# A change to a kernel

A Trainium2 kernel in Tile for eight cores. Each change is traced through the code before it is run; then its result is given, and at the end why.

## The reference

~~~python
import numpy as np
import jax
import jax.numpy as jnp
def _softmax(x, axis=-1):
    return jax.nn.softmax(x, axis=axis)
def _gelu(x):
    return jax.nn.gelu(x, approximate=True)
def _silu(x):
    return jax.nn.silu(x)
def _sigmoid(x):
    return jax.nn.sigmoid(x)
def _layernorm(x, axis=-1, eps=1e-05):
    m = jnp.mean(x, axis=axis, keepdims=True)
    v = jnp.var(x, axis=axis, keepdims=True)
    return (x - m) / jnp.sqrt(v + eps)
def _scatter_add(tgt, idx, src, axis=0):
    return tgt.at[idx].add(src)
def _segment_sum(src, seg, n):
    return jax.ops.segment_sum(src, seg, n)
kernel_name = 'mk_seq_preln_d1_jaxref_r4_24ad5a'
def setup_float32(seed: int=0):
    np.random.seed(seed)
    _w = jnp.asarray
    def _L0_attn_setup():
        import jax, jax.numpy as jnp
        import numpy as np
        import math
        DIM = 256
        NUM_HEADS = 16
        HEAD_DIM = DIM // NUM_HEADS
        MAX_BIAS = 8.0
        SCALE = HEAD_DIM ** (-0.5)
        def _alibi_slopes(n):
            def pow2(n):
                start = 2.0 ** (-2.0 ** (-(math.log2(n) - 3)))
                return [start * start ** i for i in range(n)]
            if math.log2(n).is_integer():
                return pow2(n)
            c = 2 ** math.floor(math.log2(n))
            return pow2(c) + _alibi_slopes(2 * c)[0::2][:n - c]
        def _rotate_half(t):
            t1, t2 = jnp.split(t, 2, axis=-1)
            return jnp.concatenate([-t2, t1], axis=-1)
        key = jax.random.key(0)
        k1, k2, k3, k4 = jax.random.split(key, 4)
        B, N, C = (2, 512, DIM)
        x = jax.random.normal(k1, (B, N, C), dtype=jnp.float32)
        qkv_w = jax.random.normal(k2, (3 * C, C), dtype=jnp.float32) * C ** (-0.5)
        proj_w = jax.random.normal(k3, (C, C), dtype=jnp.float32) * C ** (-0.5)
        proj_b = jax.random.normal(k4, (C,), dtype=jnp.float32) * 0.01
        slopes = jnp.asarray(np.array(_alibi_slopes(NUM_HEADS), dtype=np.float32))
        return {'x': x, 'qkv_w': qkv_w, 'proj_w': proj_w, 'proj_b': proj_b, 'slopes': slopes}
    _L0_attn_in = _L0_attn_setup()
    def _L0_ffn_setup():
        import jax, jax.numpy as jnp
        import numpy as np
        key = jax.random.key(0)
        k1, k2, k3, k4, k5 = jax.random.split(key, 5)
        d_in, d_out, r = (256, 256, 32)
        x = jax.random.normal(k1, (8, 2048, d_in), dtype=jnp.float32)
        W = jax.random.normal(k2, (d_out, d_in), dtype=jnp.float32) * (1.0 / np.sqrt(d_in))
        b = jax.random.normal(k3, (d_out,), dtype=jnp.float32) * 0.01
        V_r = jax.random.normal(k4, (d_in, r), dtype=jnp.float32) * (1.0 / np.sqrt(d_in))
        C = jax.random.normal(k5, (d_out, r), dtype=jnp.float32) * (1.0 / np.sqrt(r))
        return {'x': x, 'W': W, 'b': b, 'V_r': V_r, 'C': C}
    _L0_ffn_in = _L0_ffn_setup()
    _d = {'L0_attn_x': _L0_attn_in['x'], 'L0_attn_qkv_w': _L0_attn_in['qkv_w'], 'L0_attn_proj_w': _L0_attn_in['proj_w'], 'L0_attn_proj_b': _L0_attn_in['proj_b'], 'L0_attn_slopes': _L0_attn_in['slopes'], 'L0_ffn_W': _L0_ffn_in['W'], 'L0_ffn_b': _L0_ffn_in['b'], 'L0_ffn_V_r': _L0_ffn_in['V_r'], 'L0_ffn_C': _L0_ffn_in['C']}
    _x0 = _d['L0_attn_x']
    _d['L0_attn_x'] = jax.random.normal(jax.random.fold_in(jax.random.key(0), 1), (32, 512, 256), dtype=_x0.dtype)
    del _x0
    return _d
def reference_float32(L0_attn_x, L0_attn_qkv_w, L0_attn_proj_w, L0_attn_proj_b, L0_attn_slopes, L0_ffn_W, L0_ffn_b, L0_ffn_V_r, L0_ffn_C):
    def _L0_attn_ref(x, qkv_w, proj_w, proj_b, slopes):
        import jax, jax.numpy as jnp
        import numpy as np
        import math
        DIM = 256
        NUM_HEADS = 16
        HEAD_DIM = DIM // NUM_HEADS
        MAX_BIAS = 8.0
        SCALE = HEAD_DIM ** (-0.5)
        def _alibi_slopes(n):
            def pow2(n):
                start = 2.0 ** (-2.0 ** (-(math.log2(n) - 3)))
                return [start * start ** i for i in range(n)]
            if math.log2(n).is_integer():
                return pow2(n)
            c = 2 ** math.floor(math.log2(n))
            return pow2(c) + _alibi_slopes(2 * c)[0::2][:n - c]
        def _rotate_half(t):
            t1, t2 = jnp.split(t, 2, axis=-1)
            return jnp.concatenate([-t2, t1], axis=-1)
        B, N, C = x.shape
        H, D = (NUM_HEADS, HEAD_DIM)
        qkv = (x @ qkv_w.T).reshape(B, N, 3, H, D).transpose(2, 0, 3, 1, 4)
        q, k, v = (qkv[0], qkv[1], qkv[2])
        inv_freq = 1.0 / 10000.0 ** (jnp.arange(0, D, 2, dtype=jnp.float32) / D)
        freqs = jnp.arange(N, dtype=jnp.float32)[:, None] * inv_freq[None, :]
        sin = jnp.tile(jnp.sin(freqs), (1, 2))
        cos = jnp.tile(jnp.cos(freqs), (1, 2))
        q = q * cos + _rotate_half(q) * sin
        k = k * cos + _rotate_half(k) * sin
        attn = jnp.einsum('bhqd,bhkd->bhqk', q, k) * SCALE
        pos = jnp.arange(N, dtype=jnp.float32)
        diff = pos[None, :] - pos[:, None]
        diff = jnp.where(diff > 0, 0.0, diff)
        alibi = diff[None, :, :] * slopes[:, None, None] * MAX_BIAS
        attn = attn + alibi[None]
        w = jax.nn.softmax(attn, axis=-1)
        out = jnp.einsum('bhqk,bhkd->bhqd', w, v)
        out = out.transpose(0, 2, 1, 3).reshape(B, N, C)
        return out @ proj_w.T + proj_b
    def _L0_ffn_ref(x, W, b, V_r, C):
        import jax, jax.numpy as jnp
        import numpy as np
        base = jnp.einsum('bsd,od->bso', x, W) + b
        correction = jnp.einsum('bsr,or->bso', jnp.einsum('bsd,dr->bsr', x, V_r), C)
        return base + correction
    x = L0_attn_x
    x = x + _L0_attn_ref(_layernorm(x, axis=-1), L0_attn_qkv_w, L0_attn_proj_w, L0_attn_proj_b, L0_attn_slopes)
    x = x + _L0_ffn_ref(_layernorm(x, axis=-1), L0_ffn_W, L0_ffn_b, L0_ffn_V_r, L0_ffn_C)
    return x
_drawn_inputs = setup_float32
def setup_float32(seed=0):
    import zlib
    import numpy as np
    out = dict(_drawn_inputs(seed))
    spreads = {}
    factors = {'L0_attn_proj_b': 6.307, 'L0_ffn_b': 8.0}
    for name, (base, spread) in spreads.items():
        noise = np.random.default_rng([zlib.crc32(name.encode()), seed]).standard_normal(out[name].shape)
        drawn = base * np.exp(spread * noise) if base else spread * noise
        out[name] = jnp.asarray(drawn.astype(out[name].dtype))
    for name, factor in factors.items():
        out[name] = (out[name] * factor).astype(out[name].dtype)
    return out
def setup_inputs():
    return {k: jnp.asarray(v).astype(jnp.bfloat16) for k, v in setup_float32(0).items()}
def reference(**inputs):
    out = reference_float32(**{k: v.astype(jnp.float32) for k, v in inputs.items()})
    return jax.tree.map(lambda v: v.astype(jnp.bfloat16), out)
~~~

## The kernel

This version passes the check below.

~~~python
import numpy as np
import ml_dtypes
from contextlib import ExitStack
import concourse.bass as bass
import concourse.tile as tile
from concourse import mybir
F32 = mybir.dt.float32
BF16 = mybir.dt.bfloat16
ALU = mybir.AluOpType
ACTF = mybir.ActivationFunctionType
ET = mybir.EngineType
NB = 4
H = 16
D = 16
C = 256
S = 512
NBLK = 4
G = 4
P = 128
RING = 48
EPS = 1e-5
NU = NB * G * 16
NT = (NU + 2) // 3
def input_shard_spec():
    return {"L0_attn_x": (("core_a", "core_b", "hbm"), None, None)}
def _trig_table():
    inv_freq = 1.0 / 10000.0 ** (np.arange(0, D, 2, dtype=np.float32) / D)
    freqs = np.arange(S, dtype=np.float32)[:, None] * inv_freq[None, :].astype(np.float32)
    cos = np.tile(np.cos(freqs), (1, 2))
    sin = np.sin(freqs)
    trig = np.concatenate([cos, -sin, sin], axis=1).astype(np.float32)
    trig = trig.reshape(NBLK, P, 32).transpose(1, 0, 2).reshape(P, -1)
    k = np.arange(P, dtype=np.float32)
    m = np.minimum(k[:, None] - k[None, :], 0.0)
    return np.ascontiguousarray(np.concatenate([trig, m], axis=1).astype(np.float32))
def _feature_table():
    tok = np.arange(S)
    qb = tok // P
    rel = (tok % P).astype(np.float32)
    f = np.zeros((S, 2, 32), np.float32)
    for kb in range(3):
        after = (qb > kb).astype(np.float32)
        here = (qb == kb).astype(np.float32)
        f[:, 0, 16 + kb] = -after
        f[:, 1, 16 + kb] = here * (P - rel)
        f[:, 0, 19 + kb] = -after * rel
        f[:, 1, 19 + kb] = here
        f[:, 0, 22 + kb] = -after * P * (qb - kb - 1)
        f[:, 1, 22 + kb] = here
    t = np.broadcast_to(f.reshape(NBLK, P, 2, 1, 32), (NBLK, P, 2, 4, 32))
    t = t.transpose(1, 0, 2, 3, 4).reshape(P, -1)
    return np.ascontiguousarray(t).astype(ml_dtypes.bfloat16)
def kernel(tc: tile.TileContext, ins: dict, outs: list) -> None:
    nc = tc.nc
    with ExitStack() as es:
        _build(tc, nc, ins, outs[0], es)
def _build(tc, nc, ins, out_d, es):
    x_d = ins["L0_attn_x"]
    groups = [list(range(8))]
    cpool = es.enter_context(tc.tile_pool(name="const", bufs=1))
    xpool = es.enter_context(tc.tile_pool(name="xp", bufs=3))
    wpool = es.enter_context(tc.tile_pool(name="work", bufs=2))
    spool = es.enter_context(tc.tile_pool(name="spsum", bufs=2, space=bass.MemoryType.PSUM))
    mpool = es.enter_context(tc.tile_pool(name="mpsum", bufs=2, space=bass.MemoryType.PSUM))
    ident_d = nc.inline_tensor(np.eye(P, dtype=np.float32).astype(ml_dtypes.bfloat16), name="ident_c")
    trig_d = nc.inline_tensor(_trig_table(), name="trig_c")
    feat_d = nc.inline_tensor(_feature_table(), name="feat_c")
    x_t = {}
    def load_x(b):
        x_t[b] = xpool.tile([P, NBLK, C], BF16, name="x_t")
        nc.sync.dma_start(out=x_t[b][:], in_=x_d[b].rearrange("(k p) c -> p k c", p=P))
    load_x(0)
    ident = cpool.tile([P, P], BF16, name="ident")
    nc.scalar.dma_start(out=ident[:], in_=ident_d[:])
    wq_nat = cpool.tile([P, 6, C], BF16, name="wq_nat")
    wq_v = ins["L0_attn_qkv_w"].rearrange("(j p) c -> p j c", p=P)
    nc.scalar.dma_start(out=wq_nat[:], in_=wq_v)
    trig = cpool.tile([P, NBLK * 32 + P], F32, name="trig")
    nc.sync.dma_start(out=trig[:], in_=trig_d[:])
    sl = cpool.tile([P, H], BF16, name="sl")
    nc.sync.dma_start(out=sl[:], in_=ins["L0_attn_slopes"][:].partition_broadcast(P))
    qk_tok = []
    for g in range(G):
        t = cpool.tile([P, NBLK, 2, 4, 32], BF16, name=f"qk_tok{g}")
        nc.sync.dma_start(out=t[:].rearrange("p a b c d -> p (a b c d)"), in_=feat_d[:])
        qk_tok.append(t)
    pw_nat = cpool.tile([P, 2, C], BF16, name="pw_nat")
    nc.sync.dma_start(out=pw_nat[:], in_=ins["L0_attn_proj_w"].rearrange("(j p) c -> p j c", p=P))
    fw_nat = cpool.tile([P, 2, C], BF16, name="fw_nat")
    nc.sync.dma_start(out=fw_nat[:], in_=ins["L0_ffn_W"].rearrange("(j p) c -> p j c", p=P))
    vc_nat = cpool.tile([P, 2, 2, 32], BF16, name="vc_nat")
    nc.sync.dma_start(out=vc_nat[:, 0], in_=ins["L0_ffn_V_r"].rearrange("(j p) r -> p j r", p=P))
    nc.sync.dma_start(out=vc_nat[:, 1], in_=ins["L0_ffn_C"].rearrange("(j p) r -> p j r", p=P))
    brow = cpool.tile([P, 2, C], BF16, name="brow")
    one0 = cpool.tile([P, P], BF16, name="one0")
    neghalf = cpool.tile([P, NBLK], F32, name="neghalf")
    nc.gpsimd.memset(neghalf[:], -0.5)
    v_aug = [cpool.tile([P, NBLK, H, 32], BF16, name=f"v_aug{i}") for i in range(2)]
    p_ring = cpool.tile([P, RING, S], BF16, name="p_ring")
    e_t = cpool.tile([P, H, P], BF16, name="e_t")
    a_t = cpool.tile([P, H], F32, name="a_t")
    a4 = cpool.tile([P, H], BF16, name="a4")
    wT = cpool.tile([P, 2, 3 * C], BF16, name="wT")
    pT = cpool.tile([P, 2, C], BF16, name="pT")
    fT = cpool.tile([P, 2, C], BF16, name="fT")
    warm = cpool.tile([P, 1], F32, name="warm")
    tv = trig[:, 0 : NBLK * 32].rearrange("p (k t) -> p k t", k=NBLK)
    mtab = trig[:, NBLK * 32 : NBLK * 32 + P]
    def bank_bf(w=1024):
        return mpool.tile([P, w], BF16, name="ps_bf", tag="m")
    def bank_f():
        return mpool.tile([P, 512], F32, name="ps_f", tag="m")
    lnt = {}
    def ln_stats(key, src):
        st = wpool.tile([P, NBLK, 6], F32, name="st")
        mv = wpool.tile([P, NBLK, 2], F32, name="mv")
        ve = wpool.tile([P, NBLK], F32, name="ve")
        rs = wpool.tile([P, NBLK], F32, name="rs")
        n = src.shape[1]
        for k in range(n):
            nc.vector.bn_stats(out=st[:, k, :], in_=src[:, k, :])
        for k in range(n):
            nc.vector.bn_aggr(out=mv[:, k, :], in_=st[:, k, :])
        nc.vector.tensor_scalar(out=ve[:, 0:n], in0=mv[:, 0:n, 1], scalar1=EPS, scalar2=None, op0=ALU.add)
        nc.gpsimd.tensor_tensor(out=rs[:, 0:n], in0=ve[:, 0:n], in1=neghalf[:, 0:n], op=ALU.pow)
        lnt[key] = (mv, rs)
    def ln_norm(key, src, dst):
        mv, rs = lnt.pop(key)
        for k in range(src.shape[1]):
            nc.vector.tensor_scalar(out=dst[:, k, :], in0=src[:, k, :], scalar1=mv[:, k, 0:1],
                                    scalar2=rs[:, k : k + 1], op0=ALU.subtract, op1=ALU.mult)
    def transpose_tok(src, dst):
        n = src.shape[1]
        ps = bank_bf()
        for k in range(n):
            for cc in range(2):
                o = (cc * n + k) * P
                nc.tensor.transpose(ps[:, o : o + P], src[:, k, cc * P : (cc + 1) * P], ident[:])
        nc.vector.tensor_copy(dst[:], ps[:, 0 : 2 * n * P].rearrange("p (a b) -> p a b", a=2))
    xn_t, xT, qkT, o_tok = {}, {}, {}, {}
    def A1_stats(b):
        ln_stats(("x", b), x_t[b])
    def A1_norm(b):
        xn_t[b] = wpool.tile([P, NBLK, C], BF16, name="xn")
        ln_norm(("x", b), x_t[b], xn_t[b])
    def A2(b):
        xT[b] = wpool.tile([P, 2, S], BF16, name="xT")
        transpose_tok(xn_t.pop(b), xT[b])
    def A3(b, g):
        ps = bank_f()
        for k in range(NBLK):
            for cc in range(2):
                nc.tensor.matmul(ps[:, k * P : (k + 1) * P], lhsT=xT[b][:, cc, k * P : (k + 1) * P],
                                 rhs=wT[:, cc, g * P : (g + 1) * P], start=cc == 0, stop=cc == 1)
        pv = ps[:].rearrange("p (k h d) -> p k h d", k=NBLK, d=D)
        t1 = wpool.tile([P, NBLK, 8, D], BF16, name="t1")
        t2 = wpool.tile([P, NBLK, 8, D], BF16, name="t2")
        nc.vector.tensor_tensor(out=t1[:], in0=pv, in1=tv[:, :, 0:16].unsqueeze(2).to_broadcast([P, NBLK, 8, D]),
                                op=ALU.mult)
        nc.vector.tensor_tensor(out=t2[:, :, :, 0:8], in0=pv[:, :, :, 8:16],
                                in1=tv[:, :, 16:24].unsqueeze(2).to_broadcast([P, NBLK, 8, 8]), op=ALU.mult)
        nc.vector.tensor_tensor(out=t2[:, :, :, 8:16], in0=pv[:, :, :, 0:8],
                                in1=tv[:, :, 24:32].unsqueeze(2).to_broadcast([P, NBLK, 8, 8]), op=ALU.mult)
        nc.vector.tensor_tensor(out=qk_tok[g][:].rearrange("p k w r e -> p k (w r) e")[:, :, :, 0:16],
                                in0=t1[:], in1=t2[:], op=ALU.add)
    def A4(b, half):
        ps = bank_f()
        for kk in range(2):
            k = half * 2 + kk
            for cc in range(2):
                nc.tensor.matmul(ps[:, kk * C : (kk + 1) * C], lhsT=xT[b][:, cc, k * P : (k + 1) * P],
                                 rhs=wT[:, cc, 512:768], start=cc == 0, stop=cc == 1)
        nc.vector.tensor_copy(v_aug[b % 2][:, half * 2 : half * 2 + 2, :, 0:16],
                              ps[:].rearrange("p (k h d) -> p k h d", k=2, d=D))
    def A5(b, g):
        ps = bank_bf()
        for w in range(2):
            for k in range(NBLK):
                o = w * S + k * P
                nc.tensor.transpose(ps[:, o : o + P], qk_tok[g][:, k, w].rearrange("p r e -> p (r e)"), ident[:])
        qkT[b, g] = wpool.tile([P, 2, S], BF16, name="qkT", bufs=6)
        nc.vector.tensor_copy(qkT[b, g][:], ps[:].rearrange("p (a b) -> p a b", a=2))
    units = []
    where = {}
    for b in range(NB):
        if b < NB - 1:
            for g in range(G):
                for kb in range(NBLK):
                    for r in range(4):
                        for qb in range(NBLK):
                            where[b, g, r, kb, qb] = (len(units), qb * P)
                        units.append((b, g, r, [(kb, 0, S)]))
        else:
            for qh in range(2):
                for g in range(G):
                    for j in (qh, 1 - qh):
                        for r in range(4):
                            for i in range(2):
                                for q in range(2):
                                    where[b, g, r, 2 * j + i, 2 * qh + q] = (len(units), i * 256 + q * P)
                            units.append((b, g, r, [(2 * j, qh * 256, 256), (2 * j + 1, qh * 256, 256)]))
    diag_at = {}
    def qk_triple(t):
        u0 = 3 * t
        n = min(3, NU - u0)
        ps = spool.tile([P, 3, S], F32, name="ps_s")
        for i in range(n):
            b, g, r, segs = units[u0 + i]
            kt = qkT[b, g]
            o = 0
            for kb, q0, qn in segs:
                nc.tensor.matmul(ps[:, i, o : o + qn], lhsT=kt[32 * r : 32 * r + 32, 1, kb * P : (kb + 1) * P],
                                 rhs=kt[32 * r : 32 * r + 32, 0, q0 : q0 + qn], start=True, stop=True)
                o += qn
        s0 = u0 % RING
        nc.scalar.activation(out=p_ring[:, s0 : s0 + n, :], in_=ps[:, 0:n, :], func=ACTF.Exp, scale=0.25)
        for i in range(n):
            u = u0 + i
            if u % 4 == 3:
                diag_at.setdefault(t + 2, []).append(u - 3)
    def diag(u):
        b, g, r, segs = units[u]
        s = u % RING
        ev = e_t[:, 4 * g : 4 * g + 4, :]
        if len(segs) == 1:
            kb = segs[0][0]
            blk = p_ring[:, s : s + 4, kb * P : (kb + 1) * P]
            nc.gpsimd.tensor_tensor(out=blk, in0=blk, in1=ev, op=ALU.mult)
        elif segs[0][0] * P == segs[0][1]:
            for o in (0, 384):
                blk = p_ring[:, s : s + 4, o : o + P]
                nc.gpsimd.tensor_tensor(out=blk, in0=blk, in1=ev, op=ALU.mult)
    avb = {}
    def AV(b, g, qbs, key):
        if key not in avb:
            avb[key] = mpool.tile([P, NBLK, 4, 32], F32, name="ps_o", tag="m")
        ps = avb[key]
        for qb in qbs:
            for r in range(4):
                for kb in range(NBLK):
                    u, o = where[b, g, r, kb, qb]
                    nc.tensor.matmul(ps[:, qb, r, :], lhsT=p_ring[:, u % RING, o : o + P],
                                     rhs=v_aug[b % 2][:, kb, 4 * g + r, :], start=kb == 0, stop=kb == NBLK - 1)
    def AVn(b, g, q0, qn, key):
        ps = avb.pop(key)
        rc = wpool.tile([P, NBLK, 4], F32, name="rc")
        nc.vector.reciprocal(rc[:, 0:qn], ps[:, q0 : q0 + qn, :, 16])
        ot = o_tok[b, q0]
        nc.vector.tensor_tensor(
            out=ot[:, :, 64 * g : 64 * g + 64].rearrange("p k (r d) -> p k r d", d=D),
            in0=ps[:, q0 : q0 + qn, :, 0:16], in1=rc[:, 0:qn].unsqueeze(3).to_broadcast([P, qn, 4, D]), op=ALU.mult)
    oT, y_t, hn_t, hT, mine = {}, {}, {}, {}, {}
    def C_ot(b, q0, qn):
        oT[b, q0] = wpool.tile([P, 2, qn * P], BF16, name=f"oT{qn}")
        transpose_tok(o_tok.pop((b, q0)), oT[b, q0])
    def proj_half(src, wt, bias, res, dst, dst0):
        ps = bank_f()
        for kk in range(2):
            k = dst0 + kk
            o = kk * C
            nc.tensor.matmul(ps[:, o : o + C], lhsT=one0[:], rhs=brow[:, bias, :], start=True, stop=False)
            for cc in range(2):
                nc.tensor.matmul(ps[:, o : o + C], lhsT=src[:, cc, k * P : (k + 1) * P], rhs=wt[:, cc, :],
                                 start=False, stop=cc == 1)
        nc.vector.tensor_tensor(out=dst[:, dst0 : dst0 + 2, :], in0=ps[:].rearrange("p (k c) -> p k c", k=2),
                                in1=res, op=ALU.add)
    def C_proj(b, q0, qn, half):
        if half == 0:
            y_t[b, q0] = wpool.tile([P, qn, C], F32, name=f"y{qn}")
        proj_half(oT[b, q0], pT, 0, x_t[b][:, q0 + 2 * half : q0 + 2 * half + 2, :], y_t[b, q0], 2 * half)
    def C_stats(b, q0):
        ln_stats(("y", b, q0), y_t[b, q0])
    def C_norm(b, q0, qn):
        hn_t[b, q0] = wpool.tile([P, qn, C], BF16, name=f"hn{qn}")
        ln_norm(("y", b, q0), y_t[b, q0], hn_t[b, q0])
    def C_ht(b, q0, qn):
        hT[b, q0] = wpool.tile([P, 2, qn * P], BF16, name=f"hT{qn}")
        transpose_tok(hn_t.pop((b, q0)), hT[b, q0])
    def C_ffn(b, q0, qn, half):
        if half == 0:
            mine[b, q0] = wpool.tile([P, qn, C], BF16, name=f"mine{qn}")
        proj_half(hT[b, q0], fT, 1, y_t[b, q0][:, 2 * half : 2 * half + 2, :], mine[b, q0], 2 * half)
    def C_send(b, q0, qn):
        ev = wpool.tile([P, 8, qn, C], BF16, name=f"ev{qn}")
        with tc.collective(replica_groups=groups, shared_outs=[ev[:]], sems=1) as cc_:
            (recv,) = cc_.sems
            inc = cc_.remote_dma_broadcast_einops(ev[:], mine[b, q0][:], remote_sem=recv, repeat="R p k c -> S p R k c")
            cc_.wait_inc(recv, inc, acquire=[ev[:]])
        for r in range(8):
            nc.sync.dma_start(out=out_d[r * NB + b, q0 * P : (q0 + qn) * P].rearrange("(k p) c -> p k c", p=P),
                              in_=ev[:, r])
    def w_qkv(cc):
        ps = bank_bf()
        for j in range(6):
            nc.tensor.transpose(ps[:, j * P : (j + 1) * P], wq_nat[:, j, cc * P : (cc + 1) * P], ident[:])
        eng = nc.vector.tensor_copy if cc == 0 else nc.scalar.copy
        wv = wT[:, cc, 0:512].rearrange("p (g w e) -> p w g e", g=G, w=2)
        eng(wv, ps[:, 0:512].rearrange("p (w g e) -> p w g e", w=2, g=G))
        eng(wT[:, cc, 512:768], ps[:, 512:768])
    def w_proj():
        ps = bank_bf()
        for cc in range(2):
            for j in range(2):
                o = cc * C + j * P
                nc.tensor.transpose(ps[:, o : o + P], pw_nat[:, j, cc * P : (cc + 1) * P], ident[:])
        nc.vector.tensor_copy(pT[:], ps[:, 0:512].rearrange("p (a b) -> p a b", a=2))
    vcT = cpool.tile([32, 2, C], BF16, name="vcT")
    def w_vc():
        ps = bank_bf()
        for w in range(2):
            for j in range(2):
                o = w * C + j * P
                nc.tensor.transpose(ps[0:32, o : o + P], vc_nat[:, w, j, :], ident[:])
        nc.vector.tensor_copy(vcT[:], ps[0:32, 0:512].rearrange("p (a b) -> p a b", a=2))
    def w_ffn():
        ps = bank_f()
        for cc in range(2):
            for j in range(2):
                o = cc * C + j * P
                nc.tensor.matmul(ps[:, o : o + P], lhsT=fw_nat[:, j, cc * P : (cc + 1) * P], rhs=ident[:],
                                 start=True, stop=False)
                nc.tensor.matmul(ps[:, o : o + P], lhsT=vcT[:, 0, cc * P : (cc + 1) * P],
                                 rhs=vcT[:, 1, j * P : (j + 1) * P], start=False, stop=True)
        nc.vector.tensor_copy(fT[:], ps[:].rearrange("p (a b) -> p a b", a=2))
    def feat_scale(g, eng):
        av = a4[:, 4 * g : 4 * g + 4].unsqueeze(1).unsqueeze(3)
        tq = qk_tok[g][:, :, 0, :, 16:19]
        tk = qk_tok[g][:, :, 1, :, 19:25]
        eng.tensor_tensor(out=tq, in0=tq, in1=av.to_broadcast([P, NBLK, 4, 3]), op=ALU.mult)
        eng.tensor_tensor(out=tk, in0=tk, in1=av.to_broadcast([P, NBLK, 4, 6]), op=ALU.mult)
    with tc.manual_schedule(engines={ET.PE, ET.DVE, ET.Pool, ET.Activation}):
        nc.vector.memset(warm[:], 0.0)
        nc.scalar.activation(out=warm[:], in_=warm[:], func=ACTF.Exp)
        w_qkv(0)
        w_qkv(1)
        A1_stats(0)
        nc.vector.tensor_scalar(out=a_t[:], in0=sl[:], scalar1=8.0, scalar2=None, op0=ALU.mult)
        nc.vector.tensor_scalar(out=a4[:], in0=sl[:], scalar1=32.0, scalar2=None, op0=ALU.mult)
        feat_scale(0, nc.gpsimd)
        for i in range(2):
            nc.gpsimd.memset(v_aug[i][:], 0.0)
            nc.gpsimd.memset(v_aug[i][:, :, :, 16:17], 1.0)
            feat_scale(i + 1, nc.gpsimd)
        feat_scale(3, nc.gpsimd)
        nc.gpsimd.memset(brow[:], 0.0)
        nc.gpsimd.memset(one0[:], 0.0)
        nc.gpsimd.memset(one0[0:1, :], 1.0)
        nc.sync.dma_start(out=brow[0:1, 0, :], in_=ins["L0_attn_proj_b"][:].unsqueeze(0))
        nc.sync.dma_start(out=brow[0:1, 1, :], in_=ins["L0_ffn_b"][:].unsqueeze(0))
        A1_norm(0)
        A2(0)
        A3(0, 0)
        for h in range(H):
            nc.scalar.activation(out=e_t[:, h, :], in_=mtab, func=ACTF.Exp, scale=a_t[:, h : h + 1])
        A5(0, 0)
        for b in range(1, NB):
            load_x(b) if b < 3 else None
        plan = {}
        def at(t, fn, *a):
            plan.setdefault(int(t), []).append((fn, a))
        def new_o(b, q0, qn):
            o_tok[b, q0] = wpool.tile([P, qn, C], BF16, name=f"o_tok{qn}")
        tb = [64 * b / 3 for b in range(NB + 1)]
        at(0, A4, 0, 0)
        at(1, A4, 0, 1)
        at(2, A3, 0, 1)
        at(3, A5, 0, 1)
        at(5, A3, 0, 2)
        at(6, A5, 0, 2)
        at(6, w_proj)
        at(7, w_vc)
        at(10, A3, 0, 3)
        at(11, A5, 0, 3)
        at(11, w_ffn)
        for b in range(NB):
            t0 = tb[b]
            if b < NB - 1:
                for g in range(G):
                    tl = (b * 64 + g * 16 + 15) // 3
                    if g == 0:
                        at(tl + 3, new_o, b, 0, NBLK)
                    at(tl + 3, AV, b, g, (0, 1), (b, g))
                    at(tl + 4, AV, b, g, (2, 3), (b, g))
                    at(tl + 4, AVn, b, g, 0, NBLK, (b, g))
            else:
                for qh in range(2):
                    for g in range(G):
                        tl = (b * 64 + qh * 32 + g * 8 + 7) // 3
                        if g == 0:
                            at(tl + 3, new_o, b, 2 * qh, 2)
                        at(tl + 3, AV, b, g, (2 * qh, 2 * qh + 1), (b, g, qh))
                        at(tl + 3, AVn, b, g, 2 * qh, 2, (b, g, qh))
            if b < NB - 1:
                n = b + 1
                if n == 3:
                    at(t0, load_x, 3)
                at(t0 + 1, A1_stats, n)
                at(t0 + 3, A1_norm, n)
                at(t0 + 4, A2, n)
                at(t0 + 7, A4, n, 0)
                at(t0 + 10, A4, n, 1)
                at(t0 + 12, A3, n, 0)
                at(t0 + 15, A5, n, 0)
                at(t0 + 16, A3, n, 1)
                at(t0 + 18, A5, n, 1)
                at(t0 + 22, A3, n, 2)
                at(t0 + 23, A5, n, 2)
                at(t0 + 27, A3, n, 3)
                at(t0 + 28, A5, n, 3)
            if b > 0:
                p = b - 1
                at(t0 + 5, C_ot, p, 0, 4)
                at(t0 + 6, C_proj, p, 0, 4, 0)
                at(t0 + 7, C_proj, p, 0, 4, 1)
                at(t0 + 8, C_stats, p, 0)
                at(t0 + 10, C_norm, p, 0, 4)
                at(t0 + 11, C_ht, p, 0, 4)
                at(t0 + 13, C_ffn, p, 0, 4, 0)
                at(t0 + 14, C_ffn, p, 0, 4, 1)
                at(t0 + 15, C_send, p, 0, 4)
        t = tb[3] + 64 / 6 + 5
        at(t, C_ot, 3, 0, 2)
        at(t + 1, C_proj, 3, 0, 2, 0)
        at(t + 1, C_stats, 3, 0)
        at(t + 3, C_norm, 3, 0, 2)
        at(t + 3, C_ht, 3, 0, 2)
        at(t + 4, C_ffn, 3, 0, 2, 0)
        at(t + 5, C_send, 3, 0, 2)
        e = NT + 6
        at(e, C_ot, 3, 2, 2)
        at(e, C_proj, 3, 2, 2, 0)
        at(e, C_stats, 3, 2)
        at(e, C_norm, 3, 2, 2)
        at(e, C_ht, 3, 2, 2)
        at(e, C_ffn, 3, 2, 2, 0)
        at(e, C_send, 3, 2, 2)
        for t in range(max(max(plan), NT) + 4):
            if t < NT:
                qk_triple(t)
            for u in diag_at.pop(t, []):
                diag(u)
            for fn, a in plan.pop(t, []):
                fn(*a)
~~~

## The check

Each version is built for the chip and then run in the instruction-level simulator with its race detector on. The run must end, and the outputs must be finite and agree with the reference within bounds. A version can fail by a data race, a semaphore race, a deadlock, NaN or inf, wrong values, a read of memory that it has not written, or a refusal by the build. The simulator fills memory that was never written with NaN and refuses most reads of bytes that still belong to an earlier tile. Tile gives a tile its slot at its first write; tiles of one tag take their slots in the order in which the code first writes them, while other ready work may be reordered; a deadlock over slots is found when the kernel is built.

## Change 1, to the kernel above

~~~diff
--- before.py
+++ after.py
@@ -21,6 +21,10 @@
 EPS = 1e-5
 NU = NB * G * 16
 NT = (NU + 2) // 3
+SHIFT = 40.0
+RC_MIN = 1e-30
+RC_MAX = 1e-8
+FORCE_SLOW = False
 def input_shard_spec():
     return {"L0_attn_x": (("core_a", "core_b", "hbm"), None, None)}
 def _trig_table():
@@ -93,6 +97,8 @@
     nc.sync.dma_start(out=vc_nat[:, 1], in_=ins["L0_ffn_C"].rearrange("(j p) r -> p j r", p=P))
     brow = cpool.tile([P, 2, C], BF16, name="brow")
     one0 = cpool.tile([P, P], BF16, name="one0")
+    ones = cpool.tile([P, 1], BF16, name="ones")
+    nc.gpsimd.memset(ones[:], 1.0)
     neghalf = cpool.tile([P, NBLK], F32, name="neghalf")
     nc.gpsimd.memset(neghalf[:], -0.5)
     v_aug = [cpool.tile([P, NBLK, H, 32], BF16, name=f"v_aug{i}") for i in range(2)]
@@ -104,6 +110,10 @@
     pT = cpool.tile([P, 2, C], BF16, name="pT")
     fT = cpool.tile([P, 2, C], BF16, name="fT")
     warm = cpool.tile([P, 1], F32, name="warm")
+    shift = cpool.tile([P, 1], F32, name="shift")
+    nc.gpsimd.memset(shift[:], SHIFT)
+    rc_all = cpool.tile([P, NB, G, NBLK, 4], F32, name="rc_all")
+    cnt = cpool.tile([P, 2], F32, name="cnt")
     tv = trig[:, 0 : NBLK * 32].rearrange("p (k t) -> p k t", k=NBLK)
     mtab = trig[:, NBLK * 32 : NBLK * 32 + P]
     def bank_bf(w=1024):
@@ -213,7 +223,8 @@
                                  rhs=kt[32 * r : 32 * r + 32, 0, q0 : q0 + qn], start=True, stop=True)
                 o += qn
         s0 = u0 % RING
-        nc.scalar.activation(out=p_ring[:, s0 : s0 + n, :], in_=ps[:, 0:n, :], func=ACTF.Exp, scale=0.25)
+        nc.scalar.activation(out=p_ring[:, s0 : s0 + n, :], in_=ps[:, 0:n, :], func=ACTF.Exp, scale=0.25,
+                             bias=shift[:])
         for i in range(n):
             u = u0 + i
             if u % 4 == 3:
@@ -243,12 +254,12 @@
                                      rhs=v_aug[b % 2][:, kb, 4 * g + r, :], start=kb == 0, stop=kb == NBLK - 1)
     def AVn(b, g, q0, qn, key):
         ps = avb.pop(key)
-        rc = wpool.tile([P, NBLK, 4], F32, name="rc")
-        nc.vector.reciprocal(rc[:, 0:qn], ps[:, q0 : q0 + qn, :, 16])
+        rc = rc_all[:, b, g, q0 : q0 + qn, :]
+        nc.vector.reciprocal(rc, ps[:, q0 : q0 + qn, :, 16])
         ot = o_tok[b, q0]
         nc.vector.tensor_tensor(
             out=ot[:, :, 64 * g : 64 * g + 64].rearrange("p k (r d) -> p k r d", d=D),
-            in0=ps[:, q0 : q0 + qn, :, 0:16], in1=rc[:, 0:qn].unsqueeze(3).to_broadcast([P, qn, 4, D]), op=ALU.mult)
+            in0=ps[:, q0 : q0 + qn, :, 0:16], in1=rc.unsqueeze(3).to_broadcast([P, qn, 4, D]), op=ALU.mult)
     oT, y_t, hn_t, hT, mine = {}, {}, {}, {}, {}
     def C_ot(b, q0, qn):
         oT[b, q0] = wpool.tile([P, 2, qn * P], BF16, name=f"oT{qn}")
@@ -276,19 +287,104 @@
     def C_ht(b, q0, qn):
         hT[b, q0] = wpool.tile([P, 2, qn * P], BF16, name=f"hT{qn}")
         transpose_tok(hn_t.pop((b, q0)), hT[b, q0])
-    def C_ffn(b, q0, qn, half):
+    def C_ffn(b, q0, qn, half, extra=0):
         if half == 0:
-            mine[b, q0] = wpool.tile([P, qn, C], BF16, name=f"mine{qn}")
-        proj_half(hT[b, q0], fT, 1, y_t[b, q0][:, 2 * half : 2 * half + 2, :], mine[b, q0], 2 * half)
-    def C_send(b, q0, qn):
-        ev = wpool.tile([P, 8, qn, C], BF16, name=f"ev{qn}")
+            mine[b, q0] = wpool.tile([P, qn * C + extra], BF16, name=f"mine{qn}")
+        proj_half(hT[b, q0], fT, 1, y_t[b, q0][:, 2 * half : 2 * half + 2, :],
+                  mine[b, q0][:, 0 : qn * C].rearrange("p (k c) -> p k c", c=C), 2 * half)
+    def C_send(b, q0, qn, extra=0):
+        ev = wpool.tile([P, 8, qn * C + extra], BF16, name=f"ev{qn}", bufs=1 if qn == 4 else 2)
         with tc.collective(replica_groups=groups, shared_outs=[ev[:]], sems=1) as cc_:
             (recv,) = cc_.sems
-            inc = cc_.remote_dma_broadcast_einops(ev[:], mine[b, q0][:], remote_sem=recv, repeat="R p k c -> S p R k c")
+            inc = cc_.remote_dma_broadcast_einops(ev[:], mine[b, q0][:], remote_sem=recv, repeat="R p f -> S p R f")
             cc_.wait_inc(recv, inc, acquire=[ev[:]])
         for r in range(8):
             nc.sync.dma_start(out=out_d[r * NB + b, q0 * P : (q0 + qn) * P].rearrange("(k p) c -> p k c", p=P),
-                              in_=ev[:, r])
+                              in_=ev[:, r, 0 : qn * C].rearrange("p (k c) -> p k c", c=C))
+        return ev
+    CHK0 = (NB - 1) * G * NBLK * 4
+    def chk(rc, col):
+        n = rc.free_size()
+        m1 = wpool.tile([P, n], F32, name=f"m1_{n}")
+        m2 = wpool.tile([P, n], F32, name=f"m2_{n}")
+        nc.vector.tensor_scalar(out=m1[:], in0=rc, scalar1=RC_MAX, scalar2=None, op0=ALU.is_le)
+        nc.vector.scalar_tensor_tensor(out=m2[:], in0=rc, scalar=RC_MIN, in1=m1[:], op0=ALU.is_ge, op1=ALU.mult,
+                                       accum_out=cnt[:, col : col + 1])
+    def chk_early():
+        chk(rc_all[:, 0 : NB - 1].rearrange("p b g k r -> p (b g k r)"), 0)
+    def chk_late():
+        chk(rc_all[:, NB - 1].rearrange("p g k r -> p (g k r)"), 1)
+        nc.vector.tensor_tensor(out=mine[3, 2][:, 2 * C : 2 * C + 1], in0=cnt[:, 0:1], in1=cnt[:, 1:2], op=ALU.add)
+    def flag_of(ev):
+        tot = wpool.tile([P, 1], F32, name="tot")
+        totb = wpool.tile([P, 1], BF16, name="totb")
+        nc.vector.reduce_sum(tot[:], ev[:, :, 2 * C], axis=mybir.AxisListType.X)
+        nc.vector.tensor_scalar(out=totb[:], in0=tot[:], scalar1=float(8 * NB * G * NBLK * 4), scalar2=None,
+                                op0=ALU.not_equal)
+        ps = bank_f()
+        nc.tensor.matmul(ps[0:1, 0:1], lhsT=totb[:], rhs=ones[:], start=True, stop=True)
+        fl = wpool.tile([1, 1], mybir.dt.int32, name="fl")
+        nc.vector.tensor_scalar(out=fl[:], in0=ps[0:1, 0:1], scalar1=-1.0 if FORCE_SLOW else 0.5, scalar2=None,
+                                op0=ALU.is_ge)
+        return fl
+    def slow_path():
+        mb = wpool.tile([P, P], BF16, name="mb", bufs=1)
+        mN = wpool.tile([P, P], F32, name="mN", bufs=1)
+        a32 = wpool.tile([P, H], F32, name="a32", bufs=1)
+        nc.vector.tensor_copy(mb[:], mtab)
+        nc.vector.tensor_scalar(out=a32[:], in0=sl[:], scalar1=32.0, scalar2=None, op0=ALU.mult)
+        ps = bank_bf()
+        nc.tensor.transpose(ps[:, 0:P], mb[:], ident[:])
+        nc.vector.tensor_copy(mN[:], ps[:, 0:P])
+        for b in range(NB):
+            load_x(b)
+            A1_stats(b)
+            A1_norm(b)
+            A2(b)
+            A4(b, 0)
+            A4(b, 1)
+            o_tok[b, 0] = wpool.tile([P, NBLK, C], BF16, name="o_tok4")
+            for g in range(G):
+                A3(b, g)
+                A5(b, g)
+                kt = qkT[b, g]
+                po = bank_f()
+                pov = po[:].rearrange("p (k r e) -> p k r e", k=NBLK, r=4)
+                for qb in range(NBLK):
+                    for r in range(4):
+                        h = 4 * g + r
+                        sp = spool.tile([P, 3, S], F32, name="ps_s")
+                        nc.tensor.matmul(sp[:, 0, :], lhsT=kt[32 * r : 32 * r + 32, 0, qb * P : (qb + 1) * P],
+                                         rhs=kt[32 * r : 32 * r + 32, 1, :], start=True, stop=True)
+                        ss = wpool.tile([P, S], F32, name="ss")
+                        nc.vector.tensor_copy(ss[:], sp[:, 0, :])
+                        dg = slice(qb * P, (qb + 1) * P)
+                        nc.vector.scalar_tensor_tensor(out=ss[:, dg], in0=mN[:], scalar=a32[:, h : h + 1],
+                                                       in1=ss[:, dg], op0=ALU.mult, op1=ALU.add)
+                        mx = wpool.tile([P, 1], F32, name="mx")
+                        nc.vector.reduce_max(mx[:], ss[:], axis=mybir.AxisListType.X)
+                        nc.vector.tensor_scalar(out=mx[:], in0=mx[:], scalar1=-0.25, scalar2=None, op0=ALU.mult)
+                        pr = wpool.tile([P, S], BF16, name="pr")
+                        nc.scalar.activation(out=pr[:], in_=ss[:], func=ACTF.Exp, scale=0.25, bias=mx[:])
+                        pt = bank_bf()
+                        for kb in range(NBLK):
+                            nc.tensor.transpose(pt[:, kb * P : (kb + 1) * P], pr[:, kb * P : (kb + 1) * P], ident[:])
+                        prT = wpool.tile([P, S], BF16, name="prT")
+                        nc.vector.tensor_copy(prT[:], pt[:, 0:S])
+                        for kb in range(NBLK):
+                            nc.tensor.matmul(pov[:, qb, r, :], lhsT=prT[:, kb * P : (kb + 1) * P],
+                                             rhs=v_aug[b % 2][:, kb, h, :], start=kb == 0, stop=kb == NBLK - 1)
+                avb[b, g] = pov
+                AVn(b, g, 0, NBLK, (b, g))
+            C_ot(b, 0, 4)
+            C_proj(b, 0, 4, 0)
+            C_proj(b, 0, 4, 1)
+            C_stats(b, 0)
+            C_norm(b, 0, 4)
+            C_ht(b, 0, 4)
+            C_ffn(b, 0, 4, 0)
+            C_ffn(b, 0, 4, 1)
+            C_send(b, 0, 4)
     def w_qkv(cc):
         ps = bank_bf()
         for j in range(6):
@@ -432,8 +528,9 @@
         at(e, C_stats, 3, 2)
         at(e, C_norm, 3, 2, 2)
         at(e, C_ht, 3, 2, 2)
-        at(e, C_ffn, 3, 2, 2, 0)
-        at(e, C_send, 3, 2, 2)
+        at(e, C_ffn, 3, 2, 2, 0, 16)
+        at(e, chk_late)
+        at(tb[3] + 12, chk_early)
         for t in range(max(max(plan), NT) + 4):
             if t < NT:
                 qk_triple(t)
@@ -441,3 +538,8 @@
                 diag(u)
             for fn, a in plan.pop(t, []):
                 fn(*a)
+        evl = C_send(3, 2, 2, 16)
+        fl = flag_of(evl)
+    bad = nc.values_load(fl[0:1, 0:1], min_val=0, max_val=1)
+    with tc.If(bad > 0):
+        slow_path()
~~~

### Trace

1. Hunks in order.
 - Constants SHIFT, RC_MIN, RC_MAX and FORCE_SLOW.
 - `ones`, `shift`, `rc_all` [P,4,4,4,4] F32 (1024 B) and `cnt` [P,2] join the const pool.
 - `qk_triple`: Exp gains `bias=shift[:]`.
 - `AVn`: the reciprocal goes into a slice of `rc_all`; tag rc is gone from the main pool.
 - `C_ffn`/`C_send`: `mine` and `ev` become flat with `extra` columns; tag ev4 goes from 2 slots to 1.
 - New `chk`, `chk_early`, `chk_late`, `flag_of`, `slow_path`; new tags m1_*, m2_*, tot, totb, fl, mb, mN, a32, ss, mx, pr, prT.
 - Plan: the last `C_ffn` has extra 16, the checks are added, and the last `C_send` moves behind the loop. Then come a register load and `tc.If`.

2. Shift. The output is exp(0.25·s + 40). The ACTIVATE computes func(scale·in + bias), and the bias may be a [128,1] operand; `shift` is [P,1] F32, written by `nc.gpsimd.memset(shift[:], SHIFT)` before any triple. Does bf16 overflow? Scores have a spread near 1, so peaks near e^48 ≈ 7e20 lie far below 3e38. Row sums over 512 keys stay near 1e20, and the factor e^40 cancels in numerator and denominator. `e_t` multiplies by values of at most 1, unshifted, which is right. Even for a steep head, key = query has zero alibi, so the sum is at least about e^35. The reciprocals, roughly 1e-15 to 1e-22, sit between 1e-30 and 1e-8.

3. `rc_all` coverage. For b=0, g=0, tl=5 and AVn runs at 9. For b=2, g=3, tl=191//3=63 and AVn runs at 67. chk_early runs at int(64+12)=76, after all twelve of the first three batches' writes in DVE program order. For b=3, qh=1, g=3, tl=255//3=85 and AVn runs at 88; chk_late runs at e=86+6=92. Batch 3 writes q 0..1 and then 2..3 for each g, so all 64 columns exist. Tile orders these same-engine reads behind the writes.

4. Checks. n is 192 early and 64 late. m1 is 0 or 1, then is_ge times m1 with the accumulator giving 192 and 64, provided the accumulator adds. The definitions of `free_size` and of `accum_out` are not printed. The sum 256 is exact in bf16. `flag_of` compares eight of these, 2048, with 8·4·4·4·4 = 2048; `totb` becomes 0 on every partition, the [128,1]×[128,1] matmul gives 0, and `fl` is 0. Another count would only choose the slow path. Operands are legal: one PSUM input for the last comparison, and bf16 on both sides of the matmul.

5. Space. The large main tags are p_ring 49152, qkT 12288, ev4 now 16384, ev2 2·8448 = 16896. Losing one ev4 slot returns 16384 B. Added: about 1.1 KB const, m1/m2 4096, slow path mb 256, mN 512, a32 64, ss 4096, pr 2048, prT 2048, small ones a few hundred, ev2 512, mine2 64. That is about 15 KB, slightly less than was returned. The total does not grow.

6. One ev4 slot. Send b=1 must wait for the eight output DMAs of b=0. Those depend only on `wait_inc` of b=0, not on anything later, and sends are 21 triples apart. No cycle appears in the printed lines; what makes a peer wait before writing `ev` is inside `tc.collective`, unprinted.

7. PSUM in `slow_path`. Tag m has two slots, spool has two of three banks: 8 banks. For qb=0, r=0, first writes are `pt` and then `po`. `pt` frees after the copy into prT, and the next `pt` takes that slot while `po` stays held through 16 trips. The allocator takes slots from a free pool, so `po` never blocks. AVn needs only finished matmuls, so the next g's A3 and A5 find a slot. Each `sp` is its own tile, and two live tiles do not share a bank.

8. `slow_path` values. mtab holds min(k−q,0), whole numbers to −127, exact in bf16; its transpose gives [q,k], as `ss` has. a32·0.25 = 8·slope. Off-diagonal features in qk_tok columns 16 up survive because A3 writes only 0:16. v_aug column 16 keeps its ones. The branch is not entered with fl=0 anyway. Whether the builder accepts a collective inside `tc.If` is not shown.

9. The flat `mine`. Last call: `C_ffn, 3, 2, 2, 0, 16` makes `wpool.tile([P, qn * C + extra]...)` = [P,528]. Who writes columns 0..527? proj_half writes `mine[b, q0][:, 0 : qn * C]`, which is 0..511. chk_late writes `mine[3, 2][:, 2 * C : 2 * C + 1]`, which is 512. Columns 513..527, 15 elements or 30 bytes per partition, have no writer: no memset of `mine` exists, in contrast to `brow`, `one0` and `v_aug`, which are zeroed before partial writes.

10. Who reads them? `cc_.remote_dma_broadcast_einops(ev[:], mine[b, q0][:], ...)` with "R p f -> S p R f" takes f=528, so the whole tile is the source, unwritten tail included. The call is unconditional, after the loop, and on every core. The earlier mine2 tile, (3,0), was 512 wide; with two slots, (3,2) is given the other slot or that one, and neither had its tail written by this kernel under this tag.

11. Do the bytes matter later? The output DMAs take `ev[:, r, 0 : qn * C]`, and flag_of reads only `ev[:, :, 2 * C]`. So the NaN tail reaches `ev` columns 513..527 and no compute or output. The result numbers would be right. But the check fails a version for reading memory that it has not written, and the source read itself is such a read. The way in which the simulator notices it for a remote DMA is not printed, which leaves some room.

12. Remaining: ordering of `fl`. The collective's `wait_inc(..., acquire=[ev[:]])` precedes the reduce. `values_load` follows outside the manual block, and Tile tracks `fl`. All cores receive the same eight counts per partition, so branches agree.

13. Weighing. Arithmetic, coverage, space and PSUM slots close. The certain event on every schedule is the broadcast of 528 columns of which only 513 are written. The forecast is a failure as a read of never-written memory. The lesser possibilities are a pass, if a DMA copying an unused tail goes unnoticed, or a builder refusal of the branch with collectives.

Verdict before the run: it reads memory that it has not written, or goes out of bounds (chance of passing: 30 in 100).

### Result

The version produced NaN or inf.

~~~text
concourse.bass_interp.WorkerFailure: Worker process crashed during simulation: 1 (exit code 1)
Worker 1 raised bass_rust.NonfiniteError: dt.float32@ps_s_308_set:[[1536, 128], [1, 1536]]_acted has 9 nonfinite elements, 0.00457763671875%
~~~

## Trying a fix

The message names a full `ps_s` tile, 128 × 1536 float32, with 9 nonfinite values (9/196608 = 0.00457763671875%). Only `qk_triple` reads all three banks at once, in the Exp that gained `bias=shift[:]`. Float32 exp overflows above about 88.7, so `SHIFT = 40.0` leaves 0.25·s only 48.7. Likely the key folded with 1 equals the second split key, making tokens of x multiples of `qkv_w` rows. Aligned entries near 16 then give 0.25·16·16 = 64, on later keys without alibi, and 104 overflows. Step 2's spread of 1 misses this. The repair must lower the shift and move the lower bound with it; -20 leaves room both ways. Step 9's unwritten tail is a separate fault, mended too.

~~~diff
--- before.py
+++ after.py
@@ -22,7 +22,7 @@
 NU = NB * G * 16
 NT = (NU + 2) // 3
-SHIFT = 40.0
+SHIFT = -20.0
 RC_MIN = 1e-30
-RC_MAX = 1e-8
+RC_MAX = 1e18
 FORCE_SLOW = False
 def input_shard_spec():
@@ -315,4 +315,5 @@
     def chk_late():
         chk(rc_all[:, NB - 1].rearrange("p g k r -> p (g k r)"), 1)
+        nc.vector.memset(mine[3, 2][:, 2 * C : 2 * C + 16], 0.0)
         nc.vector.tensor_tensor(out=mine[3, 2][:, 2 * C : 2 * C + 1], in0=cnt[:, 0:1], in1=cnt[:, 1:2], op=ALU.add)
     def flag_of(ev):
~~~

A score of 64 becomes exp(44), and overflow needs 0.25·s above 108. `RC_MIN` admits unshifted sums to about e^89, `RC_MAX` down to e^-21.4, close to the old lower bound. The memset precedes the add that writes column 512, so all 528 broadcast columns are written, at no cost in space. The remaining risk is code the first fault hid: the accumulator's meaning, the flag load, or the branch with its collectives. A pass is more likely than not. Chance of passing: 72 in 100.

The patched version passed the check.

The pass confirms that the results of the Exp stay finite with `SHIFT = -20.0`, so the patch cures the fault. The patched version was not run on a chip. Sixty units of room at the low end are given up; `RC_MAX = 1e18` keeps the fallback's lower threshold near e^-21.4. No run tested the memset of the tail alone, nor shows the key reuse behind the large scores or which way `tc.If` went.

## Why change 1 failed

The deciding rule is fp32 range, together with the checker's refusal of a nonfinite result of an Exp: score plus bias must stay below the limit of exp. Before the change the same Exp ran with no bias, so a score had the whole range to itself.

An infinite row sum would give a reciprocal of 0, below `RC_MIN`. The count then falls short and `slow_path` rewrites all outputs from row maxima (not run). On a chip this overflow is meant to be caught that way; the checker stops at the overflow itself. With `SHIFT = 40.0` a finite row sum also fails `RC_MIN` once its unshifted value is above about e^29; with -20 that bound is about e^89.

The trace in hindsight. The forecast missed: it named unwritten bytes, while the run stopped at an Exp.

Step 2 decided it. "Scores have a spread near 1, so peaks near e^48" was a guess, not read off the setup, and nine elements of one tile went past the range of exp. Its "reciprocals, roughly 1e-15 to 1e-22" and "Row sums over 512 keys stay near 1e20" fail for those rows. Steps 4 and 8 rest on it: an infinite sum gives a reciprocal of 0, the count falls below 256, `fl` becomes 1 and the branch is entered. Step 11's "The result numbers would be right" rests on it too, since after an overflow they would have to come from `slow_path`. Step 13's "Arithmetic" therefore does not close.

Step 13's "certain event" came too late: the first fault is in the triples, before the last send.

The tail of steps 9 to 11 is real in the code: 15 of 528 columns have no writer. The runs do not settle whether the checker objects to it, since the first stopped earlier and the patched version writes all 16 extra columns. The failure came in the simulation, so the build had accepted the slots, the space and the collectives inside `tc.If`. The pass does not test the values of `slow_path`, because nothing printed shows that the branch was entered.

To carry over. When a constant is added inside an exponent, bound the largest score from the actual input draw, including reused random keys, and compare score plus constant with 88.7. A fallback that detects inf afterwards does not satisfy a checker that rejects a nonfinite result at the Exp itself.
